# A change to a kernel

A Trainium2 kernel in raw Bass. Each change is traced through the code before it is run; then its result is given, and at the end why.

## The inputs

From the reference program:

~~~python
kernel_name = 'mk_adaln_d1_jaxref_r8_a32c88'
~~~

The reference program's inputs, by name, type and shape:

~~~text
L0_attn_hidden_states: float32 [4, 512, 512]
L0_attn_Wq: float32 [4096, 512]
L0_attn_Wkr: float32 [512, 512]
L0_attn_Wdk: float32 [512, 512]
L0_attn_Wupk: float32 [512, 512]
L0_attn_Wupv: float32 [1024, 512]
L0_attn_Wo: float32 [512, 4096]
L0_ffn_router_weight: float32 [64, 512]
L0_ffn_router_bias: float32 [64]
L0_ffn_expert_bias: float32 [64, 512]
L0_c: float32 [4, 512]
L0_wmod: float32 [512, 3072]
~~~

## The kernel

This version passes the check below. Parts that the changes do not touch are left out, as marked.

~~~python
from contextlib import ExitStack
import numpy as np
import concourse.bass as bass
from concourse import mybir
F32 = mybir.dt.float32
F32R = mybir.dt.float32r
ALU = mybir.AluOpType
ACT = mybir.ActivationFunctionType
P = 128
BATCH, SEQ, HID = 4, 512, 512
HEADS, KV, HD = 32, 8, 128
GROUP = HEADS // KV
LOW = 64
ROPE_HALF = 32
EXPERTS = 64
CH = HID // P
QT = SEQ // P
TILES = BATCH * QT
UNITS = KV * BATCH
ALL = UNITS * GROUP
# ... lines 21 to 25 left out
KVC = NOPE + HD
CAUSAL = P * QT * (QT + 1) // 2
# ... lines 28 to 35 left out
FIRST_PARTS = [2 if c == "wk" else 1 for c in FIRST_CHUNKS]
FIRST = len(FIRST_CHUNKS)
SUB = 32
SUBS = P // SUB
BY_PE = ALL - 1
PAIRS = (ALL - 2) // 2
UPPER, LOWER = (2, 3), (0, 1)
TILE_ORDER = UPPER + LOWER
# ... lines 44 to 48 left out
KEY_OFFSET = {0: 0, 1: 512, 3: 896, 2: 1024}
T_PARTS = [("s3", [0]), ("s2", [1, 3]), ("pv", [2])]
# ... lines 51 to 64 left out
def passes(a, b):
    return [(a[0], b[1]), (a[1], b[0]), (a[0], b[0])]
# ... lines 67 to 72 left out
def chunk_landed(g, i):
    parts = [2 if c == "wk" else 1 for c in CHUNKS]
    per = sum(parts[j] for j in range(i % 2, len(CHUNKS), 2))
    first = sum(FIRST_PARTS[j] for j in range(i % 2, FIRST, 2))
    local = sum(parts[j] for j in range(i % 2, i + 1, 2))
    return g * (16 * per) + 16 * (first + local)
def first_landed(i):
    return 16 * sum(FIRST_PARTS[j] for j in range(i % 2, i + 1, 2))
def part_range(n):
    keys = T_PARTS[n][1]
    return KEY_OFFSET[keys[0]], sum((QT - kb) * P for kb in keys)
# ... lines 84 to 93 left out
def build(nc, A, out):
    ctx = ExitStack()
    with ctx:
# ... lines 97 to 129 left out
        for ws, n, size in ((PT_end, "PT_end", CAUSAL), (OT_end, "OT_end", SEQ), (OT_late, "OT_late", SEQ)):
            for p in ("hi", "lo"):
                ws.append(under_w.take(f"{n}_{p}", [P, size], F32R))
# ... lines 133 to 139 left out
        PT = [PT_hi, whole.take("PT_lo", [P, 2 * CAUSAL], F32R)]
        blocks_at = whole.at
        blocks = whole.take("blocks", [P, CAUSAL])
        blocks_v = blocks[:].rearrange("p (j s a) -> p s j a", j=SUBS, a=SUB)
# ... lines 144 to 183 left out
        for i, (lo_at, hi_at) in enumerate(((after2.at, after2.at + 4 * HID), (fourth[1], fourth[2]))):
# ... lines 185 to 191 left out
        for tiles in (gate1, shift2, scale2):
# ... lines 193 to 206 left out
        wup_hi = [r.take(f"wup_hi{i}", [P, CH, 2 * KVC], F32R)
                  for i, r in enumerate((early, Region(hi_start + SHARED * hT_bytes)))]
# ... lines 209 to 219 left out
        c_silu = under_blocks.take("c_silu", [P, CH, SUB])
# ... lines 221 to 235 left out
        wmod = [Region(at + 2 * hT_bytes).take(f"wmod{j}", [P, CH, HID]) for j, at in enumerate((hi_start, lo_start))]
# ... lines 237 to 240 left out
        bank = {n: ctx.enter_context(nc.psum_tensor(f"bank_{n}", [P, 512], F32))
# ... lines 242 to 249 left out
        v_raw = kv_raw[:].rearrange("p (i k a) -> p k i a", i=SUBS, a=SUB)
        v_parts = [w[:].rearrange("p k (i a) -> p k i a", a=SUB) for w in v]
        blocks_d = [nc.dram_tensor(f"blocks{i}", [P, CAUSAL], F32).ap() for i in range(2)]
        mod_d = nc.dram_tensor("mod_scratch", [6, BATCH, HID], F32).ap()
# ... lines 254 to 271 left out
        def heads_out(t):
            return [w[:] for w in (OT_late if moved(t) else OT_end)]
        def place_of(t):
            return slice(t % 2 * CAUSAL, (t % 2 + 1) * CAUSAL)
        def parts_of(t):
            return [w[:, place_of(t)] for w in PT] if t < ALL - 2 else [w[:] for w in (PT_late if moved(t) else PT_end)]
        def raw_of(t):
            if t == 2 * PAIRS - 2:
                return PT_first_raw[:]
            return PT_raw[:, place_of(t)] if t < ALL - 2 else PT_late_raw[:]
        def pair_done(p, tiles):
            return 2 * p + (1 if (tiles == UPPER) == (p < PAIRS - 1) else 2)
        LAST_PARTS = [(ALL - 1, LOWER), (ALL - 1, UPPER), (ALL - 2, LOWER), (ALL - 2, UPPER)]
        def head_done(t, tiles):
            return 2 * PAIRS + LAST_PARTS.index((t, tiles)) + 1
        def OT_of(p, tiles):
            return OT_upper if (p, tiles) in ((PAIRS - 2, LOWER), (PAIRS - 1, UPPER)) else OT
        def pair_bank(p, tiles):
            return bank[{(0, LOWER): "o0", (PAIRS - 1, UPPER): "s1"}.get((p, tiles), "pv")]
        def last_bank(t, tiles):
            return bank["s2" if moved(t) else "s3" if tiles == LOWER else "s1"]
        def last_queries(ap, t, tiles):
            if moved(t):
                return ap.rearrange("p (i q a) -> p i q a", i=SUBS, a=SUB)[:, :, tiles[0]:tiles[-1] + 1]
            return ap[:, tiles[0] * P:(tiles[-1] + 1) * P]
        def last_in_order(ap, t, tiles):
            if moved(t):
                return ap.rearrange("p (q i a) -> p i q a", i=SUBS, a=SUB)[:, :, tiles[0]:tiles[-1] + 1]
            return ap[:, tiles[0] * P:(tiles[-1] + 1) * P]
        def pair_queries(ap):
            return ap.rearrange("p (i q a) -> p i q a", q=2, a=SUB)
        def pair_in_order(ap):
            return ap.rearrange("p (q i a) -> p i q a", q=2, a=SUB)
# ... lines 305 to 310 left out
        def moved(t):
            return t < BY_PE
# ... lines 313 to 351 left out
        dve_tp, pool_t = sem("dve_tp"), sem("pool_t")
        dve_t = sem("dve_t")
        pe_s, pe_qp, pe_pv, pe_upper = sem("pe_s"), sem("pe_qp"), sem("pe_pv"), sem("pe_upper")
        act_t, act_exp, act_norm, act_q, act_o = (sem("act_t"), sem("act_exp"), sem("act_norm"), sem("act_q"),
                                                  sem("act_o"))
        dve_s, dve_low, dve_ri, dve_r, dve_o = (sem("dve_s"), sem("dve_low"), sem("dve_ri"), sem("dve_r"),
                                                sem("dve_o"))
        pool_a, pool_q = sem("pool_a"), sem("pool_q")
        pe_t, act_e, dve_e = sem("pe_t"), sem("act_e"), sem("dve_e")
# ... lines 361 to 376 left out
        def reader(name):
# ... lines 378 to 383 left out
            return pe_pv, lambda u: GROUP * u + int(name[2]) // 2 * 2 + 3
# ... lines 385 to 403 left out
        def tensor_program(pe):
            def modulation(j):
# ... lines 406 to 408 left out
                for c in range(CH):
                    if j == 0:
                        pe.wait_ge(d_wmod0[c], 16)
                    for k in range(CH):
                        mm = pe.matmul(bank[f"o{j}"][k * SUB:(k + 1) * SUB, 0:P], c_silu[:, c, :],
                                       wmod[j][:, c, k * P:(k + 1) * P], start=(c == 0), stop=(c == CH - 1))
                mm.then_inc(pe_mod, 1)
            def late_modulation(j):
                pe.wait_ge(d_wmod[j], 16 * CH)
                for c in range(CH):
                    for k in range(CH):
                        mm = pe.matmul(bank["s1"][k * SUB:k * SUB + BATCH, 0:P], c_keep[:, c, :],
                                       wmod_late[:, c, k * P:(k + 1) * P], start=(c == 0), stop=(c == CH - 1))
                mm.then_inc(pe_mod, 1)
            def transpose_modulation():
                pe.wait_ge(dve_mod, MOD_DONE[1])
                pe.wait_ge(d_ident, 16)
                for j in range(2):
                    mm = pe.transpose(bank["pv"][:, j * P:(j + 1) * P], modrow[:, j, :], ident[:])
                mm.then_inc(pe_modT, 1)
            def transpose_h(n):
# ... lines 430 to 440 left out
                for j in range(QT):
                    mm = pe.transpose(h_bank(n)[:, j * P:(j + 1) * P], y[:, QT * b + j, c * P:(c + 1) * P], ident[:])
                mm.then_inc(pe_xt, 1)
            def combine(i):
# ... lines 445 to 450 left out
                for m in range(CH):
                    if i == 0:
                        pe.wait_ge(split_lo, m + 2)
                    for k, (down, up) in enumerate(passes(wdk, (wup_hi[n % 2], wup_lo[n % 2]))):
                        mm = pe.matmul(ps[:, 0:2 * KVC], down[:, m, c * P:(c + 1) * P], up[:, m, :],
                                       start=(m == 0 and k == 0), stop=(m == CH - 1 and k == 2))
                mm.then_inc(pe_comb, 1)
# ... lines 458 to 466 left out
            def q_proj(t):
# ... lines 468 to 477 left out
                for c in range(CH):
                    for n, (w, x) in enumerate(passes(wq, hT)):
                        mm = pe.matmul(q_bank(t)[:], w[:, h, c, :], x[:, b * CH + c, :],
                                       start=(c == 0 and n == 0), stop=(c == CH - 1 and n == 2))
                mm.then_inc(pe_qp, 1)
            def k_proj(u):
                if u > 1:
                    pe.wait_ge(dve_s, score_read(GROUP * (u - 1) + 2, 2))
                if u == 1:
                    pe.wait_ge(act_comb, COMBINED - 1)
                if u == SHARED - 1:
                    pe.wait_ge(pool_h, SHARED * CH)
                if u == AGAIN:
                    pe.wait_ge(pool_h, BATCH * CH)
                wait_weights(u, "wk")
                b = place(u)[1]
                for c in range(CH):
                    for n, (w, x) in enumerate(passes(wk, hT)):
                        mm = pe.matmul(k_bank(u)[:], w[:, c, :], x[:, b * CH + c, :],
                                       start=(c == 0 and n == 0), stop=(c == CH - 1 and n == 2))
                mm.then_inc(pe_k, 1)
            def v_proj(u):
                if u == 1:
                    pe.wait_ge(act_comb, COMBINED)
                else:
                    pe.wait_ge(dve_kr, u + 1)
                if u > 1:
                    pe.wait_ge(dve_s, score_read(GROUP * u, 2))
                wait_weights(u, "wv")
                b = place(u)[1]
                for c in range(CH):
                    for n, (w, x) in enumerate(passes(wv, hT)):
                        mm = pe.matmul(v_bank(u)[:], w[:, c, :], x[:, b * CH + c, :],
                                       start=(c == 0 and n == 0), stop=(c == CH - 1 and n == 2))
                mm.then_inc(pe_v, 1)
            def scores(t, tiles, before=None, now=None):
                if tiles[0] == tile_order(t)[0]:
                    pe.wait_ge(pool_q, t + 1)
                    if t % GROUP == 0:
                        pe.wait_ge(pool_k, t // GROUP + 1)
                    if t > 0:
                        pe.wait_ge(dve_s, score_read(t - 1, 0))
                    if t > 5:
                        pe.wait_ge(dve_r, min(t + 2, ALL))
                u, h = t // GROUP, t % GROUP
                for qt in tiles:
                    if qt == 2 and h == 3 and 0 < u < LAST_UNIT:
                        pe.wait_ge(dve_kr, u + 2)
                    if qt == 2 and h == 1 and u > 1:
                        pe.wait_ge(dve_vt, u + 1)
                    if before is not None and logits_bank(t - 2) == f"s{qt}":
                        tile_waits((bias, before - 2), last=EARLY_TILES - 1)
                    if qt == 1 and t - 2 in MOD_STEPS:
                        pe.wait_ge(dve_mod, MOD_READ[MOD_STEPS[t - 2]])
                    if qt == 1 and before is not None:
                        tile_waits((h2T_copy, before - 1), last=EARLY_TILES - 1)
                    if qt == 1 and now is not None:
                        tile_waits((wT_copy, now - 4), last=EARLY_TILES - 1)
                    q_hi, q_lo = (q[:, qt * P:(qt + 1) * P] for q in qT[t % 2])
                    keys = (qt + 1) * P
                    if qt == 0:
                        pe.matmul(both_bank, q_hi, kT_both[:, :, 0:keys], start=True, stop=False)
                        mm = pe.matmul(score_bank[qt], q_lo, kT[0][:, 0:keys], start=False, stop=True)
                    else:
                        for n, (q, k) in enumerate(passes((q_hi, q_lo), kT)):
                            mm = pe.matmul(score_bank[qt], q, k[:, 0:keys], start=(n == 0), stop=(n == 2))
                    mm.then_inc(pe_s, 1)
            def transpose_part(t, n):
                name, keys = T_PARTS[n]
                start = KEY_OFFSET[keys[0]]
                if n == 0:
                    pe.wait_ge(act_norm, 2 * t + 1)
                if name == "pv":
                    pe.wait_ge(dve_o, pair_done(PAIRS - 1, LOWER))
                for kb in keys:
                    for qt in reversed(range(kb, QT)):
                        if n == 0 and qt == 1:
                            pe.wait_ge(act_norm, 2 * t + 2)
                        o = KEY_OFFSET[kb] - start + (qt - kb) * P
                        mm = pe.transpose(bank[name][:, o:o + P], row(t, qt)[:, kb * P:(kb + 1) * P], ident[:])
                mm.then_inc(pe_t, 1)
            def low_parts(t):
                return 2 * t if t < 2 * PAIRS - 1 else 2 * (t - 1)
# ... lines 561 to 586 stand in the diff
                ps = p_part[:].rearrange("p (i k) -> p i k", i=2 * SUBS)
                for kb in range(tiles[-1] + 1):
                    first = max(kb, tiles[0])
                    at = KEY_OFFSET[kb] // SUBS + (first - kb) * SUB
                    size = (tiles[-1] + 1 - first) * SUB
                    mm = pe.matmul(to[:, :, (first - tiles[0]) * SUB:], v_part[:, kb, :], ps[:, :, at:at + size],
                                   start=(start and kb == 0), stop=(stop and kb == tiles[-1]))
                return mm
            def values_last_pair():
                p = PAIRS - 1
                pe.wait_ge(act_t, 2 * (2 * PAIRS))
                pe.wait_ge(dve_o, pair_done(p, LOWER) - 1)
                pair_products(p, LOWER, 1, True, False)
                pair_products(p, LOWER, 2, False, False)
                pe.wait_ge(dve_s, score_read(ALL - 1, 0))
                pair_products(p, UPPER, 1, True, False)
                pair_products(p, UPPER, 2, False, False)
                pe.wait_ge(dve_t, 4)
                pe.wait_ge(pool_t, low_parts(2 * p))
                for tiles in (LOWER, UPPER):
                    pair_products(p, tiles, 0, False, True).then_inc(pe_pv, 1)
            def out_pair(p, tiles, some=None):
                u = 2 * p // GROUP
                heads = [2 * p % GROUP, 2 * p % GROUP + 1]
                pe.wait_ge(dve_o, pair_done(p, tiles))
                for h in heads:
                    wait_weights(u, f"wo{h}")
                if p == 0:
                    if 2 in (some or tiles):
                        pe.wait_ge(act_h, BATCH * CH)
                    if 3 in (some or tiles):
                        pe.wait_ge(dve_r, 7)
                    elif tiles == LOWER:
                        pe.wait_ge(dve_vt, 2)
                for j in some or tiles:
                    if heads[0] == 0 and 0 < u < LAST_UNIT:
                        pe.wait_ge(dve_y, added(u - 1, j))
                    for h in heads:
                        o_at = (2 * (j - tiles[0]) + h % 2) * P
                        for n, (o, w) in enumerate(passes(OT_of(p, tiles), wo)):
                            mm = pe.matmul(bank[f"o{j}"][:], o[:, o_at:o_at + P], w[:, h, :],
                                           start=(u < LAST_UNIT and h == 0 and n == 0),
                                           stop=(u < LAST_UNIT - 1 and h == GROUP - 1 and n == 2))
                    if heads[1] == GROUP - 1:
# ... lines 631 to 659 stand in the diff
                wait_weights(LAST_UNIT, f"wo{h}")
                for n, (o, w) in enumerate(passes(heads_out(t), wo)):
                    mm = pe.matmul(bank[f"o{j}"][:], o[:, j * P:(j + 1) * P], w[:, h, :],
                                   start=False, stop=(t == ALL - 2 and n == 2))
                if t == ALL - 2:
                    mm.then_inc(pe_op, 1)
            def ffn_transpose(i, ps):
                if 0 <= i < TILES:
                    pe.wait_ge(normed, i + 1)
                    for c in range(CH):
                        mm = pe.transpose(bank[ps][:, c * P:(c + 1) * P], normal_of(i)[:, c * P:(c + 1) * P], ident[:])
                    mm.then_inc(transposed, 1)
            def ffn_logits(i, ps):
                if 0 <= i < TILES:
                    pe.wait_ge(h2T_copy, i + 1)
                    pe.wait_ge(d_router, 32)
                    for c in range(CH):
                        mm = pe.matmul(bank[ps][:, 0:EXPERTS], h2T(i)[:, c * P:(c + 1) * P], router[:, c, :],
                                       start=(c == 0), stop=(c == CH - 1))
                    mm.then_inc(logits_done, 1)
            def ffn_weights_T(i, ps):
                if 0 <= i < TILES:
                    pe.wait_ge(w_lo, i + 1)
                    pe.transpose(bank[ps][:, 0:P], weight[i % W_RING][:].bitcast(F32), ident[:]).then_inc(wT, 1)
            def ffn_rows(i, ps):
                pe.wait_ge(h2T_copy, i + 1)
                pe.wait_ge(diagonals, 1)
                pe.wait_ge(dve_y, added(LAST_UNIT, i - EARLY_TILES))
                for c in range(CH):
                    at = slice(c * P, (c + 1) * P)
                    pe.matmul(bank[ps][:, at], h2T(i)[:, at], diagonal[:, c, :], start=(c == 0), stop=False)
            def ffn_mix(i, ps):
                if 0 <= i < TILES:
                    pe.wait_ge(wT_copy, i + 1)
                    if i % QT == 0:
                        pe.wait_ge(e_lo, i // QT + 1)
                    hi, lo = experts[i // QT % 2]
                    pe.matmul(bank[ps][:], weightT[i % W_RING][:], lo[:], start=(i < EARLY_TILES), stop=False)
                    pe.matmul(bank[ps][:], weightT[i % W_RING][:], hi[:], start=False, stop=True).then_inc(mix_done, 1)
            def tile_waits(*pairs, last=TILES - 1):
                for s, i in pairs:
                    if i >= 0:
                        pe.wait_ge(s, min(i, last) + 1)
            def step(t):
                u, h, n, before = t // GROUP, t % GROUP, ffn_tile(t), ffn_tile(t - 1)
                scores(t + 1, tile_order(t + 1), before, n)
                if h % 2 == 1 and t > 1:
                    values_pair(t // 2 - 1, LOWER)
                if 2 < t < ALL - 3:
                    q_proj(t + 3)
                if h == 1 and 0 < u < LAST_UNIT:
                    k_proj(u + 1)
                if h == 3 and 0 < u < LAST_UNIT:
                    v_proj(u + 1)
                if h % 2 == 1 and t > 1:
                    out_pair(t // 2 - 1, UPPER)
                if t in MOD_STEPS:
                    pe.wait_ge(dve_s, score_read(t + 1, 0))
                    late_modulation(MOD_STEPS[t])
                if n is not None:
                    pe.wait_ge(dve_s, score_read(t + 1, 0))
                    ffn_mix(early(n - 4), "s1")
                    ffn_logits(early(n - 2), logits_bank(t))
                if h % 2 == 0 and t > 2:
                    out_pair(t // 2 - 2, LOWER)
                if n is not None:
                    tile_waits((mixed, n - 4), last=EARLY_TILES - 1)
                    ffn_transpose(early(n - 1), "s1")
                if h % 2 == 0 and t > 0:
                    if t < ALL - 2:
                        values_pair(t // 2 - 1, UPPER)
                    else:
                        values_last_pair()
                if before is not None:
                    pe.wait_ge(dve_s, score_read(t + 1, 0))
                    ffn_weights_T(early(before - 3), "s1")
            combine(0)
            combine(1)
            combine(2)
            modulation(0)
            combine(3)
            modulation(1)
            transpose_h(0)
            transpose_h(1)
            transpose_modulation()
            combine(4)
            combine(5)
            transpose_h(2)
            combine(6)
            transpose_h(3)
            combine(7)
            combine(8)
            transpose_h(4)
            transpose_h(5)
            combine(9)
            pe.wait_ge(pool_h, CH)
            k_proj(0)
            transpose_h(6)
            pe.wait_ge(pool_h, CH)
            pe.wait_ge(dve_pro, MODT)
            q_proj(0)
            transpose_h(7)
            combine(10)
            q_proj(1)
            combine(11)
            pe.wait_ge(act_comb, SOON)
            pe.wait_ge(dve_h, 2 * CH)
            scores(0, QUERY_ORDER)
            q_proj(2)
            combine(12)
            scores(1, QUERY_ORDER)
            combine(13)
            q_proj(3)
            combine(14)
            pe.wait_ge(pool_h, CH)
            v_proj(0)
            scores(2, QUERY_ORDER)
            transpose_h(8)
            combine(15)
            transpose_h(9)
            transpose_h(10)
            pe.wait_ge(pool_h, 2 * CH)
            q_proj(4)
            transpose_h(11)
            transpose_h(12)
            pe.wait_ge(pool_h, 2 * CH)
            k_proj(1)
            transpose_h(13)
            scores(3, QUERY_ORDER)
# ... lines 789 to 796 stand in the diff
            out_pair(0, UPPER, [2])
            scores(5, tile_order(5))
            out_pair(0, UPPER, [3])
            q_proj(7)
            out_pair(0, LOWER)
            values_pair(1, UPPER)
            for t in range(5, BY_PE):
                step(t)
            for n in range(len(T_PARTS)):
                transpose_part(BY_PE, n)
            out_pair(PAIRS - 1, LOWER)
            values_last(ALL - 1, LOWER)
            values_last(ALL - 1, UPPER)
            values_last(ALL - 2, LOWER)
            for t in (ALL - 1, ALL - 2):
                for j in LOWER:
                    out_last(t, j)
            values_last(ALL - 2, UPPER)
            a, b, c, d = range(EARLY_TILES, TILES)
            out_pair(PAIRS - 1, UPPER, [2])
            ffn_transpose(a, "pv")
            out_last(ALL - 1, 2)
            out_last(ALL - 2, 2)
            ffn_logits(a, "s1")
            out_pair(PAIRS - 1, UPPER, [3])
            ffn_transpose(b, "s3")
            out_last(ALL - 1, 3)
            out_last(ALL - 2, 3)
            ffn_logits(b, "s2")
            ffn_transpose(c, "pv")
            tile_waits((bias, a))
            ffn_weights_T(a, "s1")
            ffn_rows(a, "o0")
            ffn_mix(a, "o0")
            ffn_logits(c, "s3")
            tile_waits((bias, b))
            ffn_transpose(d, "s2")
            ffn_rows(b, "o1")
            ffn_weights_T(b, "pv")
            ffn_logits(d, "s1")
            ffn_mix(b, "o1")
            ffn_rows(c, "o2")
            tile_waits((bias, c))
            ffn_weights_T(c, "s3")
            ffn_mix(c, "o2")
            ffn_rows(d, "o3")
            tile_waits((bias, d))
            ffn_weights_T(d, "s1")
            ffn_mix(d, "o3")
        def scalar_program(act):
            def split_down():
                for m in range(CH):
                    act.wait_ge(d_wdk[m], 16)
                    act.activation(wdk[0][:, m, :], wdk_in[:, m, :], ACT.Copy).then_inc(split_w, 1)
            def split_up(n):
                act.wait_ge(d_wup[n % 2], 16 * (n // 2 + 1))
                if n > 1:
                    act.wait_ge(pe_comb, CH * (n - 1))
                act.activation(wup_hi[n % 2][:], wup_in[n % 2][:], ACT.Copy).then_inc(split_w, 1)
            def combine(i):
                act.wait_ge(pe_comb, i + 1)
                if i >= 4:
                    act.wait_ge(d_wc[i % 4], 16 * (i // 4))
                act.activation(wc_out[i % 4][:], bank[COMBINE_BANKS[i]][:, 0:2 * KVC], ACT.Copy).then_inc(act_comb, 1)
            def normalise_x(b):
                act.wait_ge(pool_ln, 4 * (b + 1))
                for j in range(QT):
                    i = QT * b + j
                    m = act.activation(y[:, i, :], y[:, i, :], ACT.Identity, bias=shift_x[:, i:i + 1], scale=rstd[:, i:i + 1])
                m.then_inc(act_xn, 1)
            def split_h(n):
                act.wait_ge(dve_h, n + 1)
                if n == 2 * CH:
                    act.wait_ge(pe_mod, 2)
                act.activation(hT[0][:, n, :], h_raw[:, n, :], ACT.Copy).then_inc(act_h, 1)
            def modulate_and_split_h(n):
                b, c = n // CH, n % CH
                act.wait_ge(pe_xt, n + 1)
                act.wait_ge(dve_pro, MODT)
                scale, bias = modT[:, 1, c, b:b + 1], modT[:, 0, c, b:b + 1]
# ... lines 877 to 882 left out
            def split_chunk(g, i):
# ... lines 884 to 886 left out
                if name[:2] == "wo":
                    if g > 0:
                        act.wait_ge(pe_pv, reader(name)[1](SHARED * g - 1))
# ... lines 890 to 905 left out
            def v_split_hi(u):
                act.wait_ge(d_vr[u % 2], 16 * SUBS * (u // 2 + 1))
                if u > 0:
                    act.wait_ge(pe_pv, GROUP * u)
# ... lines 910 to 922 left out
            def split_part_hi(n):
                at, size = part_range(n)
                act.wait_ge(pe_t, n + 1)
                act.activation(PT_end[0][:, at:at + size], bank[T_PARTS[n][0]][:, 0:size], ACT.Copy).then_inc(act_e, 1)
            def split_moved_hi(t):
                act.wait_ge(d_tr[t % 2], 16 * SUBS * (t // 2 + 1))
                if 1 < t < ALL - 2:
                    act.wait_ge(pe_pv, t // 2 * 2)
                for half in range(2):
                    at = slice(half * CAUSAL // 2, (half + 1) * CAUSAL // 2)
                    act.activation(parts_of(t)[0][:, at], raw_of(t)[:, at], ACT.Copy).then_inc(act_t, 1)
            def pair_split_hi(p, tiles):
                act.wait_ge(pe_pv, pair_done(p, tiles))
                if tiles == LOWER and p < PAIRS - 2:
# ... lines 937 to 940 left out
                act.activation(pair_in_order(OT_of(p, tiles)[0][:]), pair_queries(pair_bank(p, tiles)[:]),
                               ACT.Copy).then_inc(act_o, 1)
            def last_split_hi(t, tiles):
                act.wait_ge(pe_pv, head_done(t, tiles))
                act.activation(last_in_order(heads_out(t)[0], t, tiles), last_queries(last_bank(t, tiles)[:], t, tiles),
                               ACT.Copy).then_inc(act_o, 1)
            def ffn_normal(i):
                if 0 <= i < TILES:
                    s = small[i % F_RING]
                    act.wait_ge(offset, i + 1)
                    if i >= EARLY_TILES:
                        act.wait_ge(shifted, EARLY_TILES)
                        act.wait_ge(pool_t, 2 * (2 * PAIRS - 2))
# ... lines 954 to 995 left out
            def step(t):
                u, h, n, before = t // GROUP, t % GROUP, ffn_tile(t), ffn_tile(t - 1)
                if h % 2 == 1 and t > 3:
                    pair_split_hi(t // 2 - 1, UPPER)
# ... lines 1000 to 1018 left out
                if t == ALL - 3:
                    pair_split_hi(PAIRS - 2, LOWER)
# ... lines 1021 to 1116 left out
            pair_split_hi(0, UPPER)
# ... lines 1118 to 1123 left out
            pair_split_hi(PAIRS - 1, LOWER)
            pair_split_hi(PAIRS - 1, UPPER)
            for n in range(len(T_PARTS)):
# ... lines 1127 to 1147 left out
        def vector_program(dve):
# ... lines 1149 to 1175 left out
            def transpose_modulation():
                dve.wait_ge(pe_modT, 1)
                dve.tensor_copy(modT[:].rearrange("p j c b -> p (j c) b"),
                                bank["pv"][:, 0:2 * P].rearrange("p (a b) -> p a b", b=SUB)[:, :, 0:BATCH]).then_inc(dve_pro, 1)
# ... lines 1180 to 1222 left out
            def transpose_values(u):
                dve.wait_ge(pe_v, u + 1)
                dve.wait_ge(pool_k, u + 1)
                dve.transpose(kv_raw[:].rearrange("p (j k a) -> p k j a", j=SUBS, a=SUB),
                              v_bank(u)[:].rearrange("p (k j b) -> p k j b", j=SUBS, b=SUB)).then_inc(dve_vt, 1)
# ... lines 1228 to 1250 left out
            def split_part_lo(n):
                at, size = part_range(n)
                dve.wait_ge(act_e, n + 1)
                dve.tensor_tensor(PT_end[1][:, at:at + size], bank[T_PARTS[n][0]][:, 0:size],
                                  PT_end[0][:, at:at + size].bitcast(F32), ALU.subtract).then_inc(dve_e, 1)
            def transpose_blocks(t, tiles=QUERY_ORDER):
# ... lines 1257 to 1259 left out
                for qt in tiles:
                    if qt == 1:
                        dve.wait_ge(act_norm, 2 * t + 2)
                    keys = row(t, qt).rearrange("p (k j b) -> p k j b", j=SUBS, b=SUB)
                    whole_keys = min(qt + 1, 3)
                    ins = dve.transpose(blocks_v[:, qt:qt + 3 * whole_keys - 2:3], keys[:, 0:whole_keys])
                    if qt == 3:
                        dve.transpose(blocks_v[:, KEY_OFFSET[3] // P], keys[:, 3])
                if tiles[-1] == QUERY_ORDER[-1]:
                    ins.then_inc(dve_tp, 1)
            def split_moved_lo(t, halves=(0, 1)):
                for half in halves:
                    at = slice(half * CAUSAL // 2, (half + 1) * CAUSAL // 2)
                    dve.wait_ge(act_t, 2 * t + half + 1)
                    hi, lo = parts_of(t)
                    dve.tensor_tensor(lo[:, at], raw_of(t)[:, at], hi[:, at].bitcast(F32), ALU.subtract).then_inc(dve_t, 1)
            def pair_split_lo(p, tiles):
                dve.wait_ge(act_o, pair_done(p, tiles))
                hi, lo = OT_of(p, tiles)
                dve.tensor_tensor(pair_in_order(lo[:]), pair_queries(pair_bank(p, tiles)[:]), pair_in_order(hi[:].bitcast(F32)),
                                  ALU.subtract).then_inc(dve_o, 1)
            def last_split_lo(t, tiles):
                hi, lo = heads_out(t)
                dve.wait_ge(act_o, head_done(t, tiles))
                dve.tensor_tensor(last_in_order(lo, t, tiles), last_queries(last_bank(t, tiles)[:], t, tiles),
                                  last_in_order(hi.bitcast(F32), t, tiles), ALU.subtract).then_inc(dve_o, 1)
# ... lines 1286 to 1388 left out
            def step(t):
                u, h, n, before = t // GROUP, t % GROUP, ffn_tile(t), ffn_tile(t - 1)
                if h % 2 == 1 and t > 3:
                    pair_split_lo(t // 2 - 1, UPPER)
# ... lines 1393 to 1401 left out
                if h == 2 and 0 < u < LAST_UNIT:
                    add_out(u - 1, UPPER)
# ... lines 1404 to 1411 left out
                if t == ALL - 3:
                    pair_split_lo(PAIRS - 2, LOWER)
# ... lines 1414 to 1428 left out
                elif moved(t + 1):
# ... lines 1430 to 1501 left out
            pair_split_lo(0, UPPER)
# ... lines 1503 to 1505 left out
            pair_split_lo(PAIRS - 1, LOWER)
            pair_split_lo(PAIRS - 1, UPPER)
            for n in range(len(T_PARTS)):
# ... lines 1509 to 1511 left out
            last_split_lo(ALL - 1, UPPER)
# ... lines 1513 to 1529 left out
            last_split_lo(ALL - 2, UPPER)
# ... lines 1531 to 1545 left out
        def pool_program(pool):
# ... lines 1547 to 1571 left out
            def split_moved_lo(t, halves=(0, 1)):
                for half in halves:
                    at = slice(half * CAUSAL // 2, (half + 1) * CAUSAL // 2)
                    pool.wait_ge(act_t, 2 * t + half + 1)
                    hi, lo = parts_of(t)
                    pool.tensor_tensor(lo[:, at], raw_of(t)[:, at], hi[:, at].bitcast(F32),
                                       ALU.subtract).then_inc(pool_t, 1)
# ... lines 1579 to 1729 left out
        def sync_program(sp):
# ... lines 1731 to 1738 left out
            def store_row(row, tile):
                for c in range(CH):
                    sp.dma_start(mod_d[row][:, c * P:(c + 1) * P], tile[c * SUB:c * SUB + BATCH, :]).then_inc(d_mod, 16)
# ... lines 1742 to 1762 left out
            def load_piece(g, name, slot):
                to = stage[slot]
                if name.startswith("wo"):
                    src = A["wo"][bass.ts(g * GROUP + int(name[2]), P), :]
                    sp.dma_start(to[:], src).then_inc(d_w[slot], 16)
                elif name.startswith("wq"):
                    src = A["wq"][bass.ts(g * GROUP + int(name[2]), P), :]
                    sp.dma_start(to[:], src).then_inc(d_w[slot], 16)
                elif name == "wv":
                    src = wc_rows[bass.ts(g, P), :].rearrange("p (c k) -> p c k", c=CH)[:, :, NOPE:KVC]
                    sp.dma_start(to[:].rearrange("p (c k) -> p c k", c=CH), src).then_inc(d_w[slot], 16)
                else:
                    cols = to[:].rearrange("p (a k) -> p a k", k=2 * ROPE_HALF)
# ... lines 1776 to 1778 left out
                    for_c = to[:].rearrange("p (c a k) -> p c a k", c=CH, a=2)[:, :, :, ROPE_HALF:2 * ROPE_HALF]
# ... lines 1780 to 1794 left out
            def store_split(g, i):
                name = CHUNKS[i]
                sp.wait_ge(pool_w, chunk_event(g, i) + 1 if g >= 0 else FIRST)
                for part, w in enumerate(chunk_target(name)):
                    sp.dma_start(split_d[name][g if i < 4 else g + 1, part], w.bitcast(F32)).then_inc(d_ws[name], 16)
            def load_split(name, u):
# ... lines 1801 to 1803 left out
                for part, w in enumerate(chunk_target(name)):
                    sp.dma_start(w.bitcast(F32), split_d[name][place(u)[0], part]).then_inc(d_wl[name], 16)
            def store_blocks(t):
                sp.wait_ge(dve_tp, t + 1)
                if t >= 2:
                    sp.wait_ge(d_tr[t % 2], 16 * SUBS * (t // 2))
                sp.dma_start(blocks_d[t % 2], blocks[:]).then_inc(d_tw[t % 2], 16)
            def store_values(u):
                sp.wait_ge(dve_vt, u + 1)
                if u >= 2:
                    sp.wait_ge(d_vr[u % 2], 16 * SUBS * (u // 2))
                sp.dma_start(vblocks_d[u % 2], kv_raw[:]).then_inc(d_vw[u % 2], 16)
            def load_values(u):
                sp.wait_ge(d_vw[u % 2], 16 * (u // 2 + 1))
                rows = vblocks_d[u % 2].rearrange("(i b) (j x) -> j b i x", b=SUB, j=SUBS)
                for j in range(SUBS):
                    to = kv_raw[j * SUB:(j + 1) * SUB, :].rearrange("p (i x) -> p i x", i=SUBS)
                    sp.dma_start(to, rows[j]).then_inc(d_vr[u % 2], 16)
            def load_transposed(t):
# ... lines 1823 to 1825 left out
                elif t == 2 * PAIRS - 2:
                    sp.wait_ge(shifted, EARLY_TILES)
                elif t > 1:
                    sp.wait_ge(pe_pv, t // 2 * 2)
                rows = blocks_d[t % 2].rearrange("(i b) (j x) -> j b i x", b=SUB, j=SUBS)
                for j in range(SUBS):
                    to = raw_of(t)[j * SUB:(j + 1) * SUB, :].rearrange("p (i x) -> p i x", i=SUBS)
                    sp.dma_start(to, rows[j]).then_inc(d_tr[t % 2], 16)
            def load_row(b, n):
# ... lines 1835 to 1838 left out
                to, row = ((gate1, GATE1_ROW), (shift2, GATED_SHIFT_ROW), (scale2, GATED_SCALE_ROW))[n]
                sp.dma_start(to[b][:], mod_d[row, b:b + 1, :].broadcast_to([P, HID])).then_inc(d_rows[b], 16)
# ... lines 1841 to 1861 left out
            def load_column(n):
                if n < 2 * BATCH:
                    kind, b = divmod(n, BATCH)
                    src, to = mod_d[(SHIFT2_ROW, SCALE2_ROW)[kind], b, :], modT_rows[:, kind, b]
                else:
                    src, to = mod_d[GATE2_ROW, BATCH - 1, :], gate_columns[:]
                sp.dma_start(to, src.rearrange("(c p) -> p c", p=P), allow_slow_non_contiguous=True).then_inc(d_modT, 16)
# ... lines 1869 to 1925 left out
            for t in range(1, ALL):
                if t % 2 == 1 and moved(t) and t > 1:
# ... lines 1928 to 1949 left out
                if moved(t + 1):
# ... lines 1951 to 1983 left out
            for m, s in enumerate(d_out):
# ... lines 1985 to 2032 left out
~~~

## The check

Each version is built for the chip and then run in the instruction-level simulator with its race detector on. The run must end, and the outputs must be finite and agree with the reference within bounds. A version can fail by a data race, a semaphore race, a deadlock, NaN or inf, wrong values, a read of memory that it has not written, or a refusal by the build. The simulator fills memory that was never written with NaN and refuses most reads of bytes that still belong to an earlier tile. The race detector takes semaphore waits and drains, with what follows from them, as order. Queue order serves between TensorE's matmuls and transposes, except in the row-tile case below; on another engine it does not order a compute instruction's write after an earlier compute instruction's read, whatever the distance. It also counts as data races, when nothing orders them, two engines on one PSUM bank and 32-partition quadrant, reads included; two matmuls from different row tiles of one tiling mode into one bank and quadrant; and two Pool instructions in which different Q7 cores both read or both write the same 16 partitions, the cores being counted from each operand's start partition. A wait on an engine's compute instruction covers its earlier compute instructions. Most reads of SBUF or PSUM bytes last written under another tensor's name are refused, padding included.

## Change 1, to the kernel above

~~~diff
--- before.py
+++ after.py
@@ -561,26 +561,20 @@
             def values_pair(p, tiles):
                 t = 2 * p
                 if p == 0:
-                    pe.wait_ge(dve_t, 2)
                     pe.wait_ge(dve_r, 5)
-                pe.wait_ge(pool_t, low_parts(t + 1))
+                pe.wait_ge(act_t, 2 * (t + 2))
                 if t % GROUP == 0:
                     pe.wait_ge(dve_v, t // GROUP + 1)
                 if pair_done(p, tiles) > 2:
                     pe.wait_ge(dve_o, pair_done(p, tiles) - 1)
                 elif tiles == LOWER:
                     pe.wait_ge(dve_kr, 2)
-                to = pair_bank(p, tiles)[:].rearrange("p (i k) -> p i k", i=2 * SUBS)
-                last_key = tiles[-1]
-                for kb in range(last_key + 1):
-                    first = max(kb, tiles[0])
-                    at = KEY_OFFSET[kb] // SUBS + (first - kb) * SUB
-                    size = (last_key + 1 - first) * SUB
-                    for n, (a, w) in enumerate(passes(v, PT)):
-                        ps = w[:].rearrange("p (i k) -> p i k", i=2 * SUBS)[:, :, at:at + size]
-                        mm = pe.matmul(to[:, :, (first - tiles[0]) * SUB:], a[:, kb, :], ps,
-                                       start=(kb == 0 and n == 0), stop=(kb == last_key and n == 2))
-                mm.then_inc(pe_pv, 1)
+                pair_products(p, tiles, 1, True, False)
+                pair_products(p, tiles, 2, False, False)
+                if p == 0:
+                    pe.wait_ge(dve_t, 2)
+                pe.wait_ge(pool_t, low_parts(t + 1))
+                pair_products(p, tiles, 0, False, True).then_inc(pe_pv, 1)
             def pair_products(p, tiles, n, start, stop):
                 v_part, p_part = passes(v, PT)[n]
                 to = pair_bank(p, tiles)[:].rearrange("p (i k) -> p i k", i=2 * SUBS)
@@ -631,29 +625,35 @@
                         mm.then_inc(pe_op, 1)
                     elif j == UPPER[-1]:
                         mm.then_inc(pe_upper, 1)
+            def last_products(t, tiles, n, start, stop):
+                v_part, p_part = passes(v, parts_of(t))[n]
+                last_key = tiles[-1]
+                for kb in range(last_key + 1):
+                    first = max(kb, tiles[0])
+                    if moved(t):
+                        to = last_bank(t, tiles)[:].rearrange("p (i k) -> p i k", i=SUBS)[:, :, first * SUB:
+                                                                                   (last_key + 1) * SUB]
+                        at = KEY_OFFSET[kb] // SUBS + (first - kb) * SUB
+                        ps = p_part[:].rearrange("p (i k) -> p i k", i=SUBS)[:, :, at:at + (last_key + 1 - first) * SUB]
+                    else:
+                        at = KEY_OFFSET[kb] + (first - kb) * P
+                        to = last_bank(t, tiles)[:, first * P:(last_key + 1) * P]
+                        ps = p_part[:, at:at + (last_key + 1 - first) * P]
+                    mm = pe.matmul(to, v_part[:, kb, :], ps, start=(start and kb == 0), stop=(stop and kb == last_key))
+                return mm
             def values_last(t, tiles):
                 if moved(t):
-                    pe.wait_ge(pool_t, low_parts(t) - 1)
-                    pe.wait_ge(dve_t, 5)
+                    pe.wait_ge(act_t, 2 * (t + 1))
                 else:
                     pe.wait_ge(dve_e, len(T_PARTS))
                     if tiles == UPPER:
                         pe.wait_ge(dve_o, pair_done(PAIRS - 1, UPPER))
-                last_key = tiles[-1]
-                for kb in range(last_key + 1):
-                    first = max(kb, tiles[0])
-                    for n, (a, w) in enumerate(passes(v, parts_of(t))):
-                        if moved(t):
-                            to = last_bank(t, tiles)[:].rearrange("p (i k) -> p i k", i=SUBS)[:, :, first * SUB:
-                                                                                       (last_key + 1) * SUB]
-                            at = KEY_OFFSET[kb] // SUBS + (first - kb) * SUB
-                            ps = w[:].rearrange("p (i k) -> p i k", i=SUBS)[:, :, at:at + (last_key + 1 - first) * SUB]
-                        else:
-                            at = KEY_OFFSET[kb] + (first - kb) * P
-                            to = last_bank(t, tiles)[:, first * P:(last_key + 1) * P]
-                            ps = w[:, at:at + (last_key + 1 - first) * P]
-                        mm = pe.matmul(to, a[:, kb, :], ps, start=(kb == 0 and n == 0), stop=(kb == last_key and n == 2))
-                mm.then_inc(pe_pv, 1)
+                last_products(t, tiles, 1, True, False)
+                last_products(t, tiles, 2, False, False)
+                if moved(t):
+                    pe.wait_ge(pool_t, low_parts(t) - 1)
+                    pe.wait_ge(dve_t, 5)
+                last_products(t, tiles, 0, False, True).then_inc(pe_pv, 1)
             def out_last(t, j):
                 h = t % GROUP
                 pe.wait_ge(dve_o, head_done(t, LOWER if j in LOWER else UPPER))
@@ -789,8 +789,8 @@
             transpose_h(14)
             v_proj(1)
             q_proj(5)
+            values_pair(0, UPPER)
             transpose_h(15)
-            values_pair(0, UPPER)
             scores(4, tile_order(4))
             values_pair(0, LOWER)
             q_proj(6)
~~~

### Trace

1. The hunks in order.
 - `values_pair`: `dve_t >= 2` (p = 0) and `pool_t` move from the front to between products, and `act_t >= 2*(t+2)` is added at the front. The kb/n nest becomes `pair_products` for n = 1, 2, 0. It touches banks pv and o0, `PT` and `v`.
 - `last_products` is new and `values_last` calls it for n = 1, 2, 0. For a moved t, `act_t >= 2*(t+1)` leads, and `pool_t` and `dve_t >= 5` come before n = 0. It touches banks s1, s2, s3, `PT_end` and `PT_late`.
 - Prologue: `values_pair(0, UPPER)` now precedes `transpose_h(15)`.

2. Which operands does each product read? `passes(v, PT)` gives n=0 (v_hi, PT_lo), n=1 (v_lo, PT_hi), n=2 (v_hi, PT_hi). So n = 1 and 2 read only the high part of the probabilities, and n = 0 reads the low part. The sum over n and kb still has the same three terms per kb.

3. Are high parts ready at the first trip? For p=0, t=0, the front wait is `act_t >= 4`. `split_moved_hi(t)` increments `act_t` once per half, two per tile, and the subtract waits `act_t, 2 * t + half + 1` confirm the numbering. Four covers tiles 0 and 1. Middle trip p=10, t=20: the wait is 44, which covers tiles 0 to 21. p=61, t=122: 248 covers tile 123. The counts match.

4. Are low parts ready before n=0? ALL = 32*4 = 128 and PAIRS = 63. For p=0, `dve_t >= 2` covers tile 0, and `pool_t >= low_parts(1)` = 2 covers tile 1. For t=20, `low_parts(21)` = 42 covers tiles 1 to 21. These are the removed waits with the same values, now ahead of the only product that reads `PT_lo`.

5. Is `v` ready? `dve_v >= t//GROUP + 1` remains in front of all products whenever t%4 == 0, and t%4 == 2 uses the same unit. The low half of v is read first now, but the old nest also read both halves after this same wait. The printed part of the v split shows the high part on ScalarE; `dve_v` is the gate for the completed pair in both orders.

6. Accumulation flags. LOWER: n=1, kb=0, first=0, at=0, size=2*32=64 writes all 64 columns of each of 8 groups, which is the full 512, with start. kb=1: first=1, columns from 32, size 32, no start. UPPER: kb=0 and kb=1 and kb=2 have first=2, full columns; kb=3 has first=3, the upper 32 of each group. Every later product adds to elements already marked. The Trainium skill's PSUM page says a start clears the bits of the whole bank, so the question is whether another group is open in it. Each call issues one start and finishes its group before another call begins, so none is.

7. Does an earlier start of PE writes meet a reader of pv? For pair_done > 2, `dve_o >= pair_done - 1` stays in front: p=1 UPPER waits 2, p=10 UPPER waits 20. That increment comes from the low split, which itself waits on `act_o`, so both evacuations are over. For p=0 UPPER, `dve_r >= 5` stays in front. The old `dve_t >= 2` no longer fronts it. On ScalarE, `act_t >= 4` covers at least what `pool_t >= 2` did, since the Pool subtract of tile 1 waits on it. On VectorE the front cover is now `dve_r >= 5` and `dve_v >= 1`. The last VectorE reader of pv before this point is among left-out lines. The printed `transpose_modulation` reader is far earlier, and `out_pair`'s `dve_r, 7` for bank o3 shows `dve_r` being used as a bank release. Nothing printed contradicts it.

8. p=0 LOWER on o0: by then the PE has passed `dve_t 2` and `pool_t 2` in the UPPER call, so its waits are as strong as before; `dve_kr 2` is kept.

9. Overwrite of high parts while the products run? `split_moved_hi(t)` for 1 < t < 126 waits `pe_pv, t // 2 * 2`; t=2 waits 2, both calls of pair 0. `pe_pv` is incremented only by n=0, the last product, one per call, so the numbering and its cover hold.

10. `values_last`. Order of calls: (127, LOWER) bank s3, (127, UPPER) s1, (126, LOWER) s2, (126, UPPER) s2. Tile 127 is not moved: `dve_e >= 3` leads, and it implies the high parts through `act_e`. UPPER keeps `dve_o` for bank s1. Tile 126: `act_t >= 254` equals two per tile for 0 to 126. Low parts: `low_parts(126)-1` = 249 and `dve_t` 5 are kept before n=0; pool has 246 from tiles 1 to 123, 248 with 124, and one half of 126; DVE has 2 (tile 0), 4 (tile 125), 5. The counts agree.

11. Is s2 free for (126, LOWER) now that `dve_t 5` comes later? The last printed use is the transposes of part "s2", read by `split_part_hi` and `split_part_lo(1)`; `dve_e >= 3` passed earlier on the same TensorE queue. For (126, UPPER), `out_last(126, 0)` waits `dve_o` for the LOWER head first, so its readers are gone.

12. Shapes in `last_products`. Moved, LOWER, kb=0: `to` is [128, 4, 64], ps 4 by 64. kb=1: both 4 by 32. Not moved, UPPER, kb=3: first=3, at=896−0 from `KEY_OFFSET[3]`=896, 128 columns against `to` 384:512. They are equal, and start at kb=0 covers the whole range of the call. The nested functions resolve when called, so the later definition of `pair_products` is harmless.

13. The swap. Could `values_pair(0, UPPER)` wait on something behind `transpose_h(15)`? It needs `dve_r 5` (q_proj(4), issued), `act_t 4` (scores(1), issued, then the DRAM round trip), `dve_v 1` (v_proj(0), issued), `dve_t 2` and `pool_t 2`. None of these uses h block 15 as data. It would hang only if an engine handles block 15 in program order before tile 1's split; those prologue orders are left out. The printed need for block 15 is late: `act_h, BATCH * CH` in `out_pair(0, UPPER, [2])`.

14. Could `transpose_h(15)` now overwrite pv before pair 0 is read? `h_bank(15)` is left out. The wait `act_h 16` guarding output bank o2 suggests that the last h transposes sit in o2, so the printed lines point away from pv.

15. Weighing. The regrouped products keep counts, flags and bank releases. The riskiest new access is the early high products of pair 0 into pv, closed by `dve_r, 5` and `act_t, 4` in front. The remaining risk is the swap with `transpose_h(15)`: a hang first, a pv conflict second, neither shown by a printed line. The forecast is that the version passes.

Verdict before the run: it passes the check (chance of passing: 75 in 100).

### Result

The version passed the check. It also gave the right result on a Trainium2 chip.

## Why change 1 passed

A near version failed with a data race:

~~~text
PsumBankConflict: PSUM bank conflict (core 0): PE WRITE(bank_s3) and the earlier DVE READ(bank_s3) both use PSUM bank 0, partitions 0-31, and nothing orders them: the earlier instruction is DVE instruction #3443 and engine PE is only synchronized with DVE instructions through #3441.
Prior Instruction I-20618 : DVE TensorTensor wait:S[act_e]>=1 out=[dt.float32r@PT_end_lo_69_set:[[1280, 128], [1, 512]]] in=[dt.float32@bank_s3_set:[[512, 128], [1, 512]], dt.float32@PT_end_hi_68_set:[[1280, 128], [1, 512]]] op=AluOpType.subtract  update:S[dve_e]++1
[cut]
~~~

From that version to this one:

~~~diff
--- before.py
+++ after.py
@@ -646,5 +646,5 @@
                     pe.wait_ge(act_t, 2 * (t + 1))
                 else:
-                    pe.wait_ge(act_e, len(T_PARTS))
+                    pe.wait_ge(dve_e, len(T_PARTS))
                     if tiles == UPPER:
                         pe.wait_ge(dve_o, pair_done(PAIRS - 1, UPPER))
@@ -654,6 +654,4 @@
                     pe.wait_ge(pool_t, low_parts(t) - 1)
                     pe.wait_ge(dve_t, 5)
-                else:
-                    pe.wait_ge(dve_e, len(T_PARTS))
                 last_products(t, tiles, 0, False, True).then_inc(pe_pv, 1)
             def out_last(t, j):
~~~

The easiest place to break is the start of `values_last(ALL - 1, LOWER)`. Tile 127 is not moved, so `last_bank` gives "s3". That bank also held transpose part 0 (`("s3", [0])`), which `split_part_hi(0)` and `split_part_lo(0)` read out. Products 1 and 2 need only `PT_end` high, which invites a lighter front wait. The first product already writes s3, so the front wait must also release the bank from VectorE.

This version keeps `pe.wait_ge(dve_e, len(T_PARTS))` ahead of `last_products(t, tiles, 1, True, False)`. All three low splits are therefore finished, the one reading s3 included.

The near version put `act_e` in front and `dve_e` only before product 0. `act_e` covers ScalarE's copies, not VectorE's subtract. The message names that subtract: it waits `S[act_e]>=1`, reads 512 columns of `bank_s3`, writes `PT_end_lo` and updates `dve_e`. It is #3443, while PE was ordered only through #3441. The PE instruction is not printed; likely it is the first product of tile 127 LOWER.

That two engines may not share a bank and quadrant, reads included, comes from the check and the Trainium skill's PSUM page. For pairs after the first, `dve_o` stays in front (pair 0 has `dve_r` 5 for UPPER and `dve_kr` 2 for LOWER), and for the LOWER call of moved tile 126 the earlier `dve_e` covers s2.

The trace in hindsight. Steps 10 and 11 came closest. Step 10 saw that `dve_e >= 3` leads for tile 127 but credited it only with the high parts; step 11 used it as the release of s2. Neither said that it frees s3 from `split_part_lo(0)`, the race the near version met. Step 15 instead ranked pair 0 into pv as riskiest.

The recounts hold: `act_t` 254, `pool_t` 246 + 2 + 1 = 249, `dve_t` 2 + 2 + 1 = 5.

Steps 7, 13 and 14 rested on left-out lines: the last VectorE reader of pv, the prologue orders and `h_bank(15)`. The pass settles these for the check: no hang from the swap and no conflict on pv. The chip run shows a right result.

To carry over. When products that need only the high part are moved ahead of the low-part wait, check whether that wait also released the destination PSUM bank from the engine making the low part; here `dve_e` did both for s3.
